# A change to a kernel

A Trainium2 kernel in raw Bass. Each change is traced through the code before it is run; then its result is given, and at the end why.

## The inputs

The reference program's inputs, by name, type and shape:

~~~text
L0_attn_x: float32 [16, 512, 128]
L0_attn_Wq: float32 [128, 128]
L0_attn_bq: float32 [128]
L0_attn_Wk: float32 [128, 128]
L0_attn_bk: float32 [128]
L0_attn_Wv: float32 [128, 128]
L0_attn_bv: float32 [128]
L0_attn_Wo: float32 [128, 128]
L0_attn_bo: float32 [128]
L0_ffn_gate_w: float32 [8, 128]
L0_ffn_w1: float32 [8, 512, 128]
L0_ffn_w2: float32 [8, 128, 512]
L0_ffn_w3: float32 [8, 512, 128]
~~~

## The kernel

This version passes the check below. Parts that the changes do not touch are left out, as marked.

~~~python
from contextlib import ExitStack
import numpy as np
import concourse.bass as bass
from concourse import mybir
P = 128
NB, L, D = 16, 512, 128
NH = 16
DK = D // NH
NT = NB * L
QC = L // P
HG = 4
NG = NH // HG
VW = 32
PARTS = 3
KR = PARTS * PARTS * DK
MR = 2
E, F = 8, 512
FC = F // P
HALVES = 2
TK = HALVES * P
REGION = NT + TK
FULL = 2 * NT // TK - (E - 1)
TILES = FULL + (2 * NT - FULL * TK) // P + E - 1
ROUTED = NB - 3
FIRST = 2 * ROUTED * L // TK - (E - 1)
ROW = 132
SKIP = 1 << 20
EPS = 1e-5
JITTER2 = 0.02
SCALE = float(1.0 / np.sqrt(np.float32(DK)))
BIG = 3.0e38
def layer(nc, xT, x, wqT, wkT, wvT, woT, bq, bk, bv, bo, gateT, w1T, w3T, w2T, out):
    f32, bf16, i32 = mybir.dt.float32, mybir.dt.bfloat16, mybir.dt.int32
    ALU, ACT, AXX = mybir.AluOpType, mybir.ActivationFunctionType, mybir.AxisListType.X
    parts_d = nc.dram_tensor("parts_d", [2, 2, PARTS, DK, NH * L], bf16).ap()
    y_d = nc.dram_tensor("y_d", [2 * NT, D], f32).ap()
    rows_d = nc.dram_tensor("rows_d", [E * REGION + E * TK, ROW], f32).ap()
# ... lines 38 to 41 left out
    with ctx:
        def sb(name, shape, dt=f32):
            return ctx.enter_context(nc.sbuf_tensor(name + "_sb", shape, dt))
        def sem(name):
            return ctx.enter_context(nc.semaphore(name))
        regions = [sb(f"region{n}", [P, E * F]) for n in range(4)]
        QS = [regions[n][:, :].bitcast(bf16).rearrange("p (h q) -> p h q", h=NH) for n in (0, 1)]
        KS = [regions[n][:, :].bitcast(bf16).rearrange("p (h q) -> p h q", h=NH) for n in (2, 3)]
        W1, W3, W2 = regions[0], regions[2], regions[1]
        pt_flat = [sb(f"probs{n}", [P, HG * QC * L]) for n in range(2)]
        PT = [t[:, :].rearrange("p (j c q) -> p j c q", j=HG, c=QC) for t in pt_flat]
# ... lines 53 to 59 left out
        ident = sb("ident", [P, P])
        upper = sb("upper", [P, P])
        ones = sb("ones", [P, P])
        full = [sb(f"full_{n}", [P, L]) for n in "qk"]
        qk_parts = [sb(f"{n}_parts", [P, PARTS, L], bf16) for n in "qk"]
        VE = [sb(f"values{n}", [P, QC, NH, VW]) for n in range(2)]
        notkey0 = sb("notkey0", [P, 1])
        rowmax = [sb(f"rowmax{n}", [P, HG * QC]) for n in range(2)]
        negmax = [sb(f"negmax{n}", [HG * QC, P]) for n in range(2)]
        negmax_parts = [sb(f"negmax_parts{n}", [HG * QC, MR, P], bf16) for n in range(2)]
        TN = sb("TN", [P, NG, L // VW, VW])
        recips = sb("recips", [P, 2, NG * QC * HG])
        T1, T2 = (sb(n, [P, NG, L // VW, DK]) for n in ("T1", "T2"))
        attn = sb("attn", [P, L // VW, NG, DK])
        attnT = sb("attnT", [D, L])
        attn_out = sb("attn_out", [P, QC, D])
# ... lines 76 to 81 left out
        LL = sb("logits", [P, 2, QC, E])
# ... lines 83 to 87 left out
        H = sb("H", [P, 2, QC, E])
# ... lines 89 to 100 left out
        XE = [sb(f"sent{n}", [P, QC, 2, ROW]) for n in range(2)]
# ... lines 102 to 113 left out
        def psum(name, banks):
            return ctx.enter_context(nc.psum_tensor(name, [P, banks, L], f32))
        mx_ps = [psum(f"mx_ps{n}", 2) for n in range(2)]
        ring_ps = [psum(f"ring_ps{n}", 1) for n in range(3)]
        acc_ps = psum("acc_ps", 1)
        def carve(n, at, words):
            return pt_flat[n][:, at:at + words]
        RING, YRING = 6, 3
        values_flat = VE[0][:, :, :, :].rearrange("p c h v -> p (c h v)")
        XG = [values_flat[:, n * HALVES * ROW:(n + 1) * HALVES * ROW].rearrange("p (w r) -> p w r", w=HALVES)
              for n in range(RING)]
        parts_flat = [t[:, :, :].rearrange("p t q -> p (t q)").bitcast(f32) for t in qk_parts]
        XGT = [parts_flat[1][:, n * TK:(n + 1) * TK] for n in range(2)]
        at = 0
        SG = [carve(0, at + n * FC * TK, FC * TK).rearrange("p (c q) -> p c q", c=FC) for n in range(2)]
        at += 2 * FC * TK
        HH = [carve(0, at + n * FC * TK, FC * TK).rearrange("p (c q) -> p c q", c=FC) for n in range(2)]
        at += 2 * FC * TK
        YO = [carve(0, at + n * TK, TK).rearrange("p (w d) -> p w d", w=HALVES) for n in range(YRING)]
        W1T, W3T = ([t[:, :] for t in ts] for ts in (xT_sb, full))
        up_ps, lin_ps = (mx_ps[n][:, :, :].rearrange("p k (c q) -> p (k c) q", q=TK) for n in range(2))
        xgt_ps, y_ps = ring_ps[0][:, 0, :], ring_ps[1][:, 0, :]
        def tile_by_expert(first, last):
            words = (last - first) * E
            return [parts_flat[0][0:1, n * words:(n + 1) * words].rearrange("p (t e) -> p t e", e=E) for n in range(2)]
        FRING = 5
        def carve3(n):
            return carve(1, n * L, L).rearrange("p (c d) -> p c d", c=QC)
# ... lines 142 to 146 left out
        s_ones, s_const_dve = sem("rows_of_ones"), sem("constants_dve")
# ... lines 148 to 150 left out
        s_k0_split, s_k0_step = sem("first_k_split"), sem("first_k_split_step")
        s_parts_stored = [sem(f"{n}_parts_stored") for n in "qk"]
        s_qk_loaded, UNIT_LOADS = [sem(f"qk_loaded{n}") for n in range(2 * NG)], 16 * 2 * PARTS
        s_v_step = sem("values_without_key0")
        s_mx_ready, s_mx_done = sem("mx_ready"), sem("mx_done")
        s_m_split, s_m_split_step = sem("m_split"), sem("m_split_step")
        s_m_loaded = [sem(f"m_loaded{n}") for n in range(2)]
        s_ring_ready, s_ring_done = sem("ring_ready"), sem("ring_done")
        s_pv_ready, s_acc_drained = sem("pv_ready"), sem("acc_drained")
        s_norm, s_at = sem("norm_step"), sem("attn_transposed")
        s_xb, s_ysum = sem("x_plus_bo"), sem("residual_sum")
        s_ln, s_rstd = sem("ln_step"), sem("rstd_done")
        s_xn = sem("xn_done")
# ... lines 164 to 178 left out
        UNITS, STEPS = NB * NG, 2 * QC
        PERIODS = range(-3 * NG, NB * NG)
        def is_unit(u):
            return 0 <= u < UNITS
        def is_seq(b):
            return 0 <= b < NB
        BEHIND = {(0, 5): ("px", -2), (1, 3): ("v", 1), (2, 2): ("wo", -1),
                  (3, 1): ("q", 3), (3, 4): ("xt", -1), (3, 5): ("k", 3), (3, 6): ("gl", -1)}
        ROUTE = {(0, 1): 0, (0, 2): 1, (0, 3): 2, (0, 4): 3, (1, 1): 4, (1, 6): 5}
        ring_at, ring_count = {}, 0
        for p in PERIODS:
            for k in range(STEPS):
                if is_unit(p):
                    ring_at["st", p, 2 * k] = ring_count
                    ring_at["st", p, 2 * k + 1] = ring_count + 1
                    ring_count += 2
                if k == 1 and is_unit(p + 1):
                    ring_at["mT", p + 1] = ring_count
                    ring_count += 1
                if (p % NG, k) in BEHIND:
                    name, off = BEHIND[p % NG, k]
                    if is_seq(p // NG + off):
                        ring_at[name, p // NG + off] = ring_count
                        ring_count += 1
        TAIL_RING = {(1, 1): ("px", NB - 2), (4, 0): ("wo", NB - 1), (9, 1): ("xt", NB - 1),
                     (11, 0): ("gl", NB - 1), (15, 1): ("px", NB - 1)}
        TAIL = ring_count
# ... lines 206 to 208 left out
        def bank_of(n):
            return ring_ps[n % 3 if n < TAIL else 2][:, 0, :]
        def qk_loaded(u):
            return s_qk_loaded[u % (2 * NG)], UNIT_LOADS * (u // (2 * NG) + 1)
        def split_no(b, which):
            return 2 * b + which - (b > 0)
        def split_done(b, which):
            return (s_k0_split, 1) if (b, which) == (0, 1) else (s_split, split_no(b, which) + 1)
        def halves(t):
            return HALVES if t < FULL else 1
        def rows_in(t):
            return s_xg[t % RING], 16 * (t // RING + 1)
        def rows_out(t):
            return s_y_out[t % YRING], 16 * sum(halves(n) for n in range(t % YRING, t + 1, YRING))
        def is_tile(t):
            return 0 <= t < TILES
        SPARE, SENT = 16, 16 * 2 * QC
        NORM, LN, RT, SENT_STEPS, OFFS = 6, 2 * QC, 20, 4, QC + 1
        block = ctx.enter_context(nc.Block())
        @block.sync
        def _(sp):
            def load_xT(b):
                if is_seq(b - 2):
                    sp.wait_ge(s_ring_ready, ring_at["v", b - 2] + 1)
                sp.dma_start(xT_sb[b % 2][:, :], xT[:, b * L:(b + 1) * L]).then_inc(s_xT[b % 2], 16)
            load_xT(0)
# ... lines 235 to 238 left out
            for j in range(HG):
                sp.dma_start(wo_sb[VW * j:VW * (j + 1), :],
                             woT.rearrange("(g j d) n -> j g d n", j=HG, d=DK)[j]).then_inc(s_weights, 16)
            sp.dma_start(bv_sb[:, :], bv.to_broadcast([P, D])).then_inc(s_weights, 16)
            sp.dma_start(bo_sb[:, :], bo.to_broadcast([P, D])).then_inc(s_weights, 16)
            def load_x(b):
                if is_seq(b - 1):
                    sp.wait_ge(s_ysum, b)
                sp.dma_start(x_sb[:, :, :], x_b[b]).then_inc(s_x, 16)
            def store_parts(b, which):
                sp.wait_ge(*split_done(b, which))
                if is_seq(b - 2):
                    for g in range(NG):
                        sp.wait_ge(*qk_loaded(NG * (b - 2) + g))
                sp.dma_start(parts_d[b % 2, which].rearrange("t d (h q) -> (d h) t q", q=L),
                             qk_parts[which][:, :, :]).then_inc(s_parts_stored[which], 16)
            def load_qk(u):
                b, g = divmod(u, NG)
                if g == 0:
                    sp.wait_ge(s_parts_stored[0], 16 * (b + 1))
                    sp.wait_ge(s_parts_stored[1], 16 * (b + 1))
                if is_unit(u - 2 * NG):
                    sp.wait_ge(s_ring_ready, ring_at["st", u - 2 * NG, 15] + 1)
                else:
                    sp.wait_ge(s_ones, b % 2 + 1)
                heads = slice(HG * g * L, HG * (g + 1) * L)
                stored_q, stored_k = (parts_d[b % 2, which][:, :, heads] for which in range(2))
                s_loaded = qk_loaded(u)[0]
                for a in range(PARTS):
                    rows = slice(PARTS * DK * a, PARTS * DK * (a + 1))
                    sp.dma_start(QS[b % 2][rows, HG * g:HG * (g + 1), :],
                                 stored_q[a].unsqueeze(1).to_broadcast([DK, PARTS, HG * L])).then_inc(s_loaded, 16)
                    sp.dma_start(KS[b % 2][rows, HG * g:HG * (g + 1), :],
                                 stored_k.rearrange("t d q -> d t q")).then_inc(s_loaded, 16)
            def move_negmax(u):
                b, g = divmod(u, NG)
                sp.wait_ge(s_m_split, u + 1)
                for t in range(MR):
                    sp.dma_start(QS[b % 2][KR + t:KR + t + 1, HG * g:HG * (g + 1), :]
                                 .rearrange("o h (c q) -> o (h c) q", c=QC),
                                 negmax_parts[u % 2][:, t, :]).then_inc(s_m_loaded[u % 2], 16)
            def load_weights(u, s_loaded, *weights):
                sp.wait_ge(s_ring_ready, ring_at["st", u, 15] + 1)
                words = slice(E * F // NG * (u % NG), E * F // NG * (u % NG + 1))
                for dst, src in weights:
                    sp.dma_start(dst[:, words], src[:, words]).then_inc(s_loaded, 16)
            for p in PERIODS:
                b, g = divmod(p, NG)
                if is_unit(p + 1):
                    move_negmax(p + 1)
                if g == 0 and is_seq(b - 1):
                    load_x(b - 1)
                if g == 1 and is_seq(b + 2):
                    store_parts(b + 2, 0)
                if g == 2:
                    if is_seq(b + 2):
                        store_parts(b + 2, 1)
                    if 0 < b + 3 < NB:
                        load_xT(b + 3)
                if is_unit(p + 6):
                    load_qk(p + 6)
                if UNITS - 2 * NG < p <= UNITS - NG:
                    load_weights(p - 1, s_w13, (W1, w1T), (W3, w3T))
                elif p > UNITS - NG:
                    load_weights(p - 1, s_w2, (W2, w2T))
            def pad_ends():
                sp.wait_ge(s_ends, 1)
                for e in range(E):
                    end = sp.value_load(end_i[0:1, e:e + 1], min_val=0, max_val=E * REGION - TK)
                    sp.dma_start(rows_d[bass.ds(end, TK), :].rearrange("(w p) r -> p w r", w=HALVES),
                                 padrow[:, :].unsqueeze(1).to_broadcast([P, HALVES, ROW])).then_inc(s_pad, 16)
# ... lines 310 to 330 left out
            def final_load(b):
                if b >= FRING:
                    sp.wait_ge(s_f_sum, b - FRING + 1)
                for s, rows in enumerate((Y0, Y1)):
                    sp.dma_start(rows[b % FRING], y_f[s, b]).then_inc(s_f_in[b % FRING], 16)
# ... lines 336 to 340 left out
        def _(pe):
            def ring_bank(*what):
                n = ring_at[what]
                if n >= 3:
                    pe.wait_ge(s_ring_done, n - 2 if n < TAIL else n)
                return bank_of(n)
            def maxima(u, k):
                b, g = divmod(u, NG)
                n = STEPS * u + k
                if n >= 2:
                    pe.wait_ge(s_mx_done, n - 1)
                if k == 0:
                    pe.wait_ge(*qk_loaded(u))
                h = HG * g + k // 2
                for i in range(2):
                    c = 2 * (k % 2) + i
                    last = nc.tensor.matmul(mx_ps[n % 2][:, i, :], QS[b % 2][0:KR, h, P * c:P * (c + 1)],
                                            KS[b % 2][0:KR, h, :], start=True, stop=True)
                last.then_inc(s_mx_ready, 1)
            def scores(u, i):
                b, g = divmod(u, NG)
                h, c = HG * g + i // QC, i % QC
                bank = ring_bank("st", u, i)
                if i == 0:
                    pe.wait_ge(s_m_loaded[u % 2], 16 * MR * (u // 2 + 1))
                nc.tensor.matmul(bank, KS[b % 2][0:KR + MR, h, P * c:P * (c + 1)],
                                 QS[b % 2][0:KR + MR, h, :], start=True, stop=True).then_inc(s_ring_ready, 1)
            def values(u, c):
                b, g = divmod(u, NG)
                if c == 0:
                    if u > 0:
                        pe.wait_ge(s_acc_drained, u)
                    pe.wait_ge(s_ring_done, ring_at["st", u, 15] + 1)
                    pe.wait_ge(s_v_step, 3 * (b + 1))
                for j in range(HG):
                    last = nc.tensor.matmul(acc_ps[VW * j:VW * (j + 1), 0, :], VE[b % 2][:, c, HG * g + j, :],
                                            PT[u % 2][:, j, c, :], start=(c == 0), stop=(c == QC - 1))
                if c == QC - 1:
                    last.then_inc(s_pv_ready, 1)
            def negmax_to_rows(u):
                bank = ring_bank("mT", u)
                pe.wait_ge(s_mx_done, STEPS * (u + 1))
                nc.tensor.transpose(bank[0:HG * QC, 0:P], rowmax[u % 2][:, :], ident[:, :])\
                  .then_inc(s_ring_ready, 1)
            def behind(name, b):
                bank = ring_bank(name, b)
                if name == "q":
                    pe.wait_ge(s_xT[b % 2], 16 * (b // 2 + 1))
                    last = nc.tensor.matmul(bank, wq_sb[:, :], xT_sb[b % 2][:, :], start=True, stop=True)
                elif name == "k":
                    last = nc.tensor.matmul(bank, wk_sb[:, :], xT_sb[b % 2][:, :], start=True, stop=True)
                elif name == "v":
                    if b == 0:
                        pe.wait_ge(s_weights, s_weights_last)
                        pe.wait_ge(s_const, 1)
                    for c in range(QC):
                        last = nc.tensor.matmul(bank[:, P * c:P * (c + 1)], xT_sb[b % 2][:, P * c:P * (c + 1)],
                                                wv_sb[:, :], start=True, stop=True)
                elif name == "wo":
                    pe.wait_ge(s_at, b + 1)
                    if b == 0:
                        pe.wait_ge(s_woh, 1)
                    for c in range(QC):
                        last = nc.tensor.matmul(bank[:, P * c:P * (c + 1)], attnT[:, P * c:P * (c + 1)],
                                                woh_sb[:, :], start=True, stop=True)
                elif name == "xt":
                    pe.wait_ge(s_xn, b + 1)
                    for c in range(QC):
                        last = nc.tensor.transpose(bank[:, P * c:P * (c + 1)], xn[:, c, :], ident[:, :])
                elif name == "gl":
                    pe.wait_ge(s_ring_done, ring_at["xt", b] + 1)
                    for c in range(QC):
                        last = nc.tensor.matmul(bank[:, E * c:E * (c + 1)], xnT[:, c, :], gate_sb[:, :],
                                                start=True, stop=True)
                elif name == "px":
                    pe.wait_ge(s_rt, RT * b + 12)
                    nc.tensor.matmul(bank[:, 0:QC * E], upper[:, :], Hs[:, :, :], start=True, stop=True)
                    last = nc.tensor.matmul(bank[:, QC * E:2 * QC * E], ones[:, :], Hs[:, :, :],
                                            start=True, stop=True)
                last.then_inc(s_ring_ready, 1)
            pe.wait_ge(s_weights_qk, s_weights_qk_last)
            for p in PERIODS:
                b, g = divmod(p, NG)
                for k in range(STEPS):
                    if is_unit(p):
                        scores(p, 2 * k)
                    if is_unit(p + 2):
                        maxima(p + 2, k)
                    if is_unit(p):
                        scores(p, 2 * k + 1)
                    if is_unit(p - 1) and k % 2 == 1:
                        values(p - 1, k // 2)
                    if k == 1 and is_unit(p + 1):
                        negmax_to_rows(p + 1)
                    if (g, k) in BEHIND:
                        name, off = BEHIND[g, k]
                        if is_seq(b + off):
                            behind(name, b + off)
            def tile_in(t):
                pe.wait_ge(*rows_in(t))
                for w in range(halves(t)):
                    last = nc.tensor.transpose(xgt_ps[:, TK * (t % 2) + P * w:TK * (t % 2) + P * (w + 1)],
                                               XG[t % RING][:, w, 0:P], ident[:, :])
                last.then_inc(s_xgt_ready, 1)
            def tile_up(t):
                pe.wait_ge(s_xgt, t + 1)
                pe.wait_ge(s_w_copied, 2 * t + 1)
                if t >= 1:
                    pe.wait_ge(s_silu, t)
                for c in range(FC):
                    n = P * halves(t)
                    last = nc.tensor.matmul(up_ps[:, c, 0:n], W1T[t % 2][:, P * c:P * (c + 1)], XGT[t % 2][:, 0:n],
                                            start=True, stop=True)
                last.then_inc(s_up, 1)
            def tile_lin(t):
                pe.wait_ge(s_w_copied, 2 * t + 2)
                if t >= 1:
                    pe.wait_ge(s_h, t)
                for c in range(FC):
                    n = P * halves(t)
                    last = nc.tensor.matmul(lin_ps[:, c, 0:n], W3T[t % 2][:, P * c:P * (c + 1)], XGT[t % 2][:, 0:n],
                                            start=True, stop=True)
                last.then_inc(s_lin, 1)
# ... lines 464 to 478 left out
            def beside(t, place):
                if t == 0:
                    for c in (0, 1) if place == 0 else (2, 3):
                        values(UNITS - 1, c)
                if (t, place) in TAIL_RING:
                    behind(*TAIL_RING[t, place])
            pe.wait_ge(s_tab_done, 1)
            pe.wait_ge(s_ring_done, TAIL)
            pe.wait_ge(s_mx_done, STEPS * UNITS)
            tile_in(0)
            for t in range(TILES + 1):
# ... lines 490 to 508 left out
        def _(act):
            act.wait_ge(s_weights_qk, s_weights_qk_last)
            def ring_bank(*what):
                act.wait_ge(s_ring_ready, ring_at[what] + 1)
                return bank_of(ring_at[what])
            def exp_chunk(u, i):
                if i == 0 and u >= 2:
                    act.wait_ge(s_pv_ready, u - 1)
                nc.scalar.activation(PT[u % 2][:, i // QC, i % QC, :], ring_bank("st", u, i),
                                     ACT.Exp, scale=SCALE).then_inc(s_ring_done, 1)
            def negmax_rows(u):
                if u >= 2:
                    act.wait_ge(s_m_split, u - 1)
                nc.scalar.activation(negmax[u % 2][:, :], ring_bank("mT", u)[0:HG * QC, 0:P], ACT.Copy)\
                  .then_inc(s_ring_done, 1)
            def behind(name, b):
                bank = ring_bank(name, b)
                if name in ("q", "k"):
                    which = int(name == "k")
                    if b > 0:
                        act.wait_ge(*split_done(b - 1, which))
                    done = nc.scalar.activation(full[which][:, :], bank, ACT.Identity, bias=(bq_sb, bk_sb)[which][:, 0:1])
                elif name == "v":
                    if b == 0:
                        act.wait_ge(s_weights, s_weights_last)
                        nc.scalar.activation(woh_sb[:, :], wo_sb[:, :], ACT.Copy, scale=0.5).then_inc(s_woh, 1)
                        act.wait_ge(s_const_dve, 10)
                    if b >= 2:
                        act.wait_ge(s_pv_ready, NG * (b - 1))
                    done = nc.scalar.activation(VE[b % 2][:, :, :, DK:2 * DK],
                                                bank.rearrange("p (c h d) -> p c h d", c=QC, h=NH), ACT.Copy)
                elif name == "wo":
                    if b > 0:
                        act.wait_ge(s_ysum, b)
                    done = nc.scalar.activation(attn_out[:, :, :], bank.rearrange("p (c d) -> p c d", c=QC), ACT.Copy)
                elif name == "xt":
                    done = nc.scalar.activation(xnT[:, :, :], bank.rearrange("p (c q) -> p c q", c=QC), ACT.Copy)
                elif name == "gl":
                    if b > 0:
                        act.wait_ge(s_rt, RT * b)
                    nc.scalar.activation(mags[:, :, :], bank[:, 0:QC * E].rearrange("p (c e) -> p c e", c=QC), ACT.Abs)
                    done = nc.scalar.activation(LL[:, 0, :, :],
                                                bank[:, 0:QC * E].rearrange("p (c e) -> p c e", c=QC), ACT.Copy)
                elif name == "px":
                    done = nc.scalar.activation(prefix[:, :, :, :], bank[:, 0:2 * QC * E]
                                                .rearrange("p (s c e) -> p s c e", s=2, c=QC), ACT.Copy)
                done.then_inc(s_ring_done, 1)
            def routing_exp(b):
                act.wait_ge(s_rt, RT * b + 8)
                nc.scalar.activation(expd[:, :, :, :], dist[:, :, :, :], ACT.Exp, scale=-1.0).then_inc(s_expd, 1)
            for p in PERIODS:
                b, g = divmod(p, NG)
                for k in range(STEPS):
                    if is_unit(p):
                        exp_chunk(p, 2 * k)
                        exp_chunk(p, 2 * k + 1)
                    if k == 1 and is_unit(p + 1):
                        negmax_rows(p + 1)
                    if (g, k) in BEHIND:
                        name, off = BEHIND[g, k]
                        if is_seq(b + off):
                            behind(name, b + off)
                    if (g, k) == (0, 4) and is_seq(b - 2):
                        routing_exp(b - 2)
            def copy_weights(t):
                if t >= 2:
                    act.wait_ge(s_lin, t - 1)
                if t == FIRST:
                    act.wait_ge(s_tab_done, 3)
                expert = act.value_load(woff_i[0:1, t:t + 1], min_val=0, max_val=(E - 1) * F)
                for to, held in ((W1T, W1), (W3T, W3)):
                    nc.scalar.activation(to[t % 2], held[:, bass.ds(expert, F)], ACT.Copy, scale=2.0)\
                      .then_inc(s_w_copied, 1)
            def tile_in(t):
                act.wait_ge(s_xgt_ready, t + 1)
                n = P * halves(t)
                nc.scalar.activation(XGT[t % 2][:, 0:n], xgt_ps[:, TK * (t % 2):TK * (t % 2) + n], ACT.Copy)\
                  .then_inc(s_xgt, 1)
            act.wait_ge(s_tab_done, 1)
            act.wait_ge(s_w13, 16 * 2 * NG)
            act.wait_ge(*split_done(NB - 1, 1))
            copy_weights(0)
            act.wait_ge(s_parts_stored[1], 16 * NB)
            tile_in(0)
            for t in range(TILES):
                if is_tile(t + 1):
                    copy_weights(t + 1)
                act.wait_ge(s_up, t + 1)
                if t == 0:
                    act.wait_ge(s_pv_ready, UNITS - 1)
                n = P * halves(t)
                nc.scalar.activation(SG[t % 2][:, :, 0:n], up_ps[:, :, 0:n], ACT.Silu).then_inc(s_silu, 1)
# ... lines 601 to 607 left out
            for b in range(NB):
                act.wait_ge(s_f_rstd, 4 * (b + 1))
                if b >= FRING:
                    act.wait_ge(s_f_stored[b % FRING], 16 * (b // FRING))
                for c in range(QC):
                    last = nc.scalar.activation(RES[b % FRING][:, c, :], sum_ps[b % 4][:, P * c:P * (c + 1)], ACT.Identity,
                                                scale=f_rstd[:, b % 2, c:c + 1], bias=f_shift[:, b % 2, c:c + 1])
                last.then_inc(s_f_norm, 1)
                act.wait_ge(s_f_norm, b + 1)
                nc.scalar.dma_start(out_f[b], RES[b % FRING]).then_inc(s_f_stored[b % FRING], 16)
        @block.vector
        def _(dve):
            V = nc.vector
            step_of = [0]
            def cst(ins):
                step_of[0] += 1
                ins.then_inc(s_const_dve, 1)
                dve.wait_ge(s_const_dve, step_of[0])
            two_ones = float(np.array([0x3F803F80], np.uint32).view(np.float32)[0])
            V.memset(regions[2][64:P, :], two_ones).then_inc(s_ones, 1)
            dve.wait_ge(s_ring_done, ring_at["k", 0] + 1)
            exact, parts = full[1], qk_parts[1]
            V.tensor_copy(parts[:, 0, :], exact[:, :]).then_inc(s_k0_step, 1)
            dve.wait_ge(s_k0_step, 1)
            V.tensor_tensor(exact[:, :], exact[:, :], parts[:, 0, :], ALU.subtract).then_inc(s_k0_step, 1)
            dve.wait_ge(s_k0_step, 2)
            V.tensor_copy(parts[:, 1, :], exact[:, :]).then_inc(s_k0_step, 1)
            dve.wait_ge(s_k0_step, 3)
            V.tensor_tensor(parts[:, 2, :], exact[:, :], parts[:, 1, :], ALU.subtract).then_inc(s_k0_split, 1)
            V.memset(regions[3][64:P, :], two_ones).then_inc(s_ones, 1)
            dve.wait_ge(s_const, 1)
# ... lines 639 to 642 left out
                cst(V.memset(VE[n][:, :, :, 2 * DK + 1], 1.0))
                cst(V.tensor_scalar(VE[n][:, 0, :, 2 * DK + 1], VE[n][:, 0, :, 2 * DK + 1], notkey0[:, 0:1],
                                    None, ALU.mult))
            def maxima(u, k):
                n = STEPS * u + k
                if k == 0 and u >= 2:
                    dve.wait_ge(s_ring_ready, ring_at["mT", u - 2] + 1)
                dve.wait_ge(s_mx_ready, n + 1)
                V.tensor_reduce(rowmax[u % 2][:, 2 * k:2 * k + 2], mx_ps[n % 2][:, :, :], axis=AXX, op=ALU.max,
                                negate=True).then_inc(s_mx_done, 1)
            def sums_by_query(u):
                b, g = divmod(u, NG)
                if g == 0 and b > 0:
                    dve.wait_ge(s_norm, NORM * b)
                dve.wait_ge(s_pv_ready, u + 1)
                V.transpose(TN[:, g, :, :].rearrange("p c v -> p (c v)"), acc_ps[:, 0, :]).then_inc(s_acc_drained, 1)
            SUMS = TN[:, :, :, :].rearrange("p g c v -> p (g c) v")
            z, z2 = SUMS[:, :, 2 * DK], SUMS[:, :, 2 * DK + 1]
            r1, r2 = recips[:, 0, :], recips[:, 1, :]
            def reciprocals(b):
                dve.wait_ge(s_acc_drained, NG * (b + 1))
                V.scalar_tensor_tensor(out=r2, in0=z, scalar=1e-9, in1=z2, op0=ALU.mult, op1=ALU.max)\
                 .then_inc(s_norm, 1)
                V.reciprocal(r1, z).then_inc(s_norm, 1)
                dve.wait_ge(s_norm, NORM * b + 1)
                V.reciprocal(r2, r2).then_inc(s_norm, 1)
            def attn_to_rows(b):
                dve.wait_ge(s_norm, NORM * (b + 1))
                if b > 0:
                    dve.wait_ge(s_ring_ready, ring_at["wo", b - 1] + 1)
                V.transpose(attnT[:, :], attn[:, :, :, :].rearrange("p c g d -> p (c g d)")).then_inc(s_at, 1)
            def ln_stats(b):
                dve.wait_ge(s_ysum, b + 1)
                for c in range(QC):
                    V.bn_stats(stats[:, c, :], ysum[:, c, :]).then_inc(s_ln, 1)
            def ln_moments(b):
                for c in range(QC):
                    dve.wait_ge(s_ln, LN * b + c + QC)
                    V.bn_aggr(meanvar[:, c, :], stats[:, c, :]).then_inc(s_ln, 1)
            def ln_apply(b):
                dve.wait_ge(s_rstd, 2 * (b + 1))
                if b > 0:
                    dve.wait_ge(s_ring_ready, ring_at["xt", b - 1] + 1)
                    dve.wait_ge(s_sent_step, SENT_STEPS * b)
                for c in range(QC):
                    last = V.tensor_scalar(xn[:, c, :], ysum[:, c, :], meanvar[:, c, 0:1], rstd[:, c:c + 1],
                                           ALU.subtract, ALU.mult)
                last.then_inc(s_xn, 1)
            H1, H2 = H[:, 0, :, :], H[:, 1, :, :]
            L1, L2 = LL[:, 0, :, :], LL[:, 1, :, :]
            def per_chunk(x):
                return x.unsqueeze(2).to_broadcast([P, QC, E])
            def per_choice(x):
                return x.unsqueeze(1).to_broadcast([P, 2, QC, E])
            def route(rb, part):
                par = rb % 2
                def rt(n):
                    dve.wait_ge(s_rt, RT * rb + n)
                def best(s, step):
                    V.tensor_reduce(top[:, s, :], LL[:, s, :, :], axis=AXX, op=ALU.max).then_inc(s_rt, 1)
                    rt(step + 1)
                    V.scalar_tensor_tensor(out=dist[:, s, :, :], in0=LL[:, s, :, :], scalar=-1.0,
                                           in1=per_chunk(top[:, s, :]), op0=ALU.mult, op1=ALU.add).then_inc(s_rt, 1)
                def first_of_best(s, step):
                    rt(step)
                    V.scalar_tensor_tensor(out=absl[:, :, :], in0=dist[:, s, :, :], scalar=0.0, in1=rev[:, :, :],
                                           op0=ALU.is_equal, op1=ALU.mult).then_inc(s_rt, 1)
                    rt(step + 1)
                    V.tensor_reduce(rank[:, :], absl[:, :, :], axis=AXX, op=ALU.max).then_inc(s_rt, 1)
                if part == 0:
                    dve.wait_ge(s_ring_done, ring_at["gl", rb] + 1)
                    best(0, 0)
                    first_of_best(0, 2)
# ... lines 716 to 756 left out
            def tb(ins):
                step_of_tab[0] += 1
                ins.then_inc(s_tab, 1)
                dve.wait_ge(s_tab, step_of_tab[0])
            cnt, tiles, cum, taken, move, upto, start = (tabc[:, n, :] for n in range(7))
            tile_no, expert, row0, woff = (tab[:, n, :] for n in range(4))
            def whole_tiles(n, rows):
                tb(V.tensor_copy(tabi[:, :], n))
                tb(V.tensor_scalar(tabi[:, :], tabi[:, :], rows.bit_length() - 1, None, ALU.logical_shift_right))
                tb(V.tensor_copy(tiles, tabi[:, :]))
            def running_sum():
                of, into = padded[:, 0, :], padded[:, 1, :]
                tb(V.tensor_copy(of[:, E:2 * E], tiles))
                for shift in (1, 2):
                    tb(V.tensor_tensor(into[:, E:2 * E], of[:, E:2 * E], of[:, E - shift:2 * E - shift], ALU.add))
                    of, into = into, of
                tb(V.tensor_tensor(cum, of[:, E:2 * E], of[:, E - 4:2 * E - 4], ALU.add))
            def tile_places(first, last):
                ge, gn = tile_by_expert(first, last)
                which = slice(first, last)
                no = tab[:, 4, 0:last - first]
                def by_tile(x):
                    return x.unsqueeze(1).to_broadcast([1, last - first, E])
# ... lines 780 to 786 left out
                tb(V.tensor_reduce(no, gn, axis=AXX, op=ALU.add))
            def tile_rows(first, last, rows):
                which = slice(first, last)
                no = tab[:, 4, 0:last - first]
                tb(V.tensor_tensor(no, tile_no[:, 0:last - first], no, ALU.add))
                tb(V.tensor_tensor(no, no, start[:, 0:1].to_broadcast([1, last - first]), ALU.add))
                tb(V.tensor_scalar(row0[:, which], expert[:, which], float(REGION), None, ALU.mult))
                tb(V.scalar_tensor_tensor(out=row0[:, which], in0=no, scalar=float(rows), in1=row0[:, which],
                                          op0=ALU.mult, op1=ALU.add))
                tb(V.tensor_copy(row0_i[:, which], row0[:, which]))
                tb(V.tensor_scalar(woff[:, which], expert[:, which], float(E - 1), float(F), ALU.min, ALU.mult))
                V.tensor_copy(woff_i[:, which], woff[:, which]).then_inc(s_tab_done, 1)
            def take(n):
                tb(V.tensor_scalar(upto, cum, float(n), None, ALU.min))
                tb(V.tensor_tensor(upto[:, 1:E], upto[:, 1:E], cum[:, 0:E - 1], ALU.subtract))
                tb(V.tensor_scalar(upto, upto, 0.0, None, ALU.max))
                tb(V.tensor_tensor(taken, taken, upto, ALU.add))
            def first_tables():
                dve.wait_ge(s_parts_stored[0], 16 * NB)
                dve.wait_ge(s_offs, OFFS * ROUTED + 1)
                tb(V.memset(padded[:, :, :], 0.0))
                tb(V.memset(taken, 0.0))
                tb(V.memset(start, 0.0))
                tb(V.tensor_tensor(cnt, offs[0:1, 0, :], eoff[0:1, :], ALU.subtract))
                whole_tiles(cnt, TK)
                running_sum()
                tile_places(0, FIRST)
                tile_rows(0, FIRST, TK)
                take(FIRST)
            def full_by_expert():
                tb(V.tensor_tensor(cnt, offs[0:1, QC, :], eoff[0:1, :], ALU.subtract))
                whole_tiles(cnt, TK)
                tb(V.tensor_tensor(tiles, tiles, taken, ALU.subtract))
                tb(V.tensor_copy(start, taken))
                running_sum()
            def rest_by_expert():
                tb(V.tensor_scalar_add(cnt, cnt, float(P - 1)))
                whole_tiles(cnt, P)
                tb(V.tensor_scalar(start, taken, float(HALVES), None, ALU.mult))
                tb(V.tensor_tensor(tiles, tiles, start, ALU.subtract))
                running_sum()
            for p in PERIODS:
                b, g = divmod(p, NG)
                for k in range(STEPS):
                    if k == 0 and is_unit(p - 2):
                        sums_by_query(p - 2)
                    if is_unit(p + 2):
                        maxima(p + 2, k)
                    if is_seq(b - 1):
                        if (g, k) == (1, 2):
                            reciprocals(b - 1)
                        elif (g, k) == (1, 7):
                            attn_to_rows(b - 1)
                        elif (g, k) == (2, 5):
                            ln_stats(b - 1)
# ... lines 842 to 925 left out
        def _(pool):
            G = nc.gpsimd
            step_of = [0]
            def cst(ins):
                step_of[0] += 1
                ins.then_inc(s_pool_const, 1)
                pool.wait_ge(s_pool_const, step_of[0])
# ... lines 933 to 948 left out
            cst(G.iota(tab[:, 0, :], pattern=[[1, TILES]], base=0, channel_multiplier=0,
                       allow_small_or_imprecise_dtypes=True))
            cst(G.memset(padrow[:, :], 0.0))
            cst(G.memset(padrow[:, D:D + 1].bitcast(i32), SKIP))
            G.memset(rank[:, :], 0.0).then_inc(s_const, 1)
            def split_negmax(u):
                pool.wait_ge(s_ring_done, ring_at["mT", u] + 1)
                if u >= 2:
                    pool.wait_ge(s_m_loaded[u % 2], 16 * MR * (u // 2))
                G.tensor_copy(negmax_parts[u % 2][:, 0, :], negmax[u % 2][:, :]).then_inc(s_m_split_step, 1)
                pool.wait_ge(s_m_split_step, u + 1)
                G.tensor_tensor(negmax_parts[u % 2][:, 1, :], negmax[u % 2][:, :], negmax_parts[u % 2][:, 0, :],
                                ALU.subtract).then_inc(s_m_split, 1)
            def split_qk(b, which):
                n = split_no(b, which)
                exact, parts = full[which], qk_parts[which]
                pool.wait_ge(s_ring_done, ring_at["qk"[which], b] + 1)
                if b > 0:
                    pool.wait_ge(s_parts_stored[which], 16 * b)
                G.tensor_copy(parts[:, 0, :], exact[:, :]).then_inc(s_split_step, 1)
                pool.wait_ge(s_split_step, 3 * n + 1)
                G.tensor_tensor(exact[:, :], exact[:, :], parts[:, 0, :], ALU.subtract).then_inc(s_split_step, 1)
                pool.wait_ge(s_split_step, 3 * n + 2)
                G.tensor_copy(parts[:, 1, :], exact[:, :]).then_inc(s_split_step, 1)
                pool.wait_ge(s_split_step, 3 * n + 3)
                G.tensor_tensor(parts[:, 2, :], exact[:, :], parts[:, 1, :], ALU.subtract).then_inc(s_split, 1)
            def values_without_key0(b):
                VEb = VE[b % 2]
                pool.wait_ge(s_ring_done, ring_at["v", b] + 1)
                if b == 0:
                    pool.wait_ge(s_weights, s_weights_last)
                G.tensor_tensor(VEb[:, :, :, 0:DK], VEb[:, :, :, DK:2 * DK],
                                bv_sb[:, :].rearrange("p (h d) -> p h d", h=NH).unsqueeze(1)
                                           .to_broadcast([P, QC, NH, DK]), ALU.add).then_inc(s_v_step, 1)
                pool.wait_ge(s_v_step, 3 * b + 1)
                G.tensor_scalar(VEb[:, 0, :, DK:2 * DK], VEb[:, 0, :, 0:DK], notkey0[:, 0:1], None,
                                ALU.mult).then_inc(s_v_step, 1)
                G.tensor_copy(VEb[:, 1:QC, :, DK:2 * DK], VEb[:, 1:QC, :, 0:DK]).then_inc(s_v_step, 1)
            def normalise(b):
                SUMS = TN[:, :, :, :].rearrange("p g c v -> p (g c) v")
                def by_head(t):
                    return t[:, :, :, :].rearrange("p g c d -> p (g c) d")
                def per_head(n):
                    return recips[:, n, :].unsqueeze(2).to_broadcast([P, NG * L // VW, DK])
# ... lines 993 to 1000 left out
            def add_bo(b):
                pool.wait_ge(s_x, 16 * (b + 1))
                if b == 0:
                    pool.wait_ge(s_weights, s_weights_last)
                G.tensor_tensor(x_sb[:, :, :], x_sb[:, :, :],
                                bo_sb[:, :].unsqueeze(1).to_broadcast([P, QC, D]), ALU.add).then_inc(s_xb, 1)
            def residual(b):
                pool.wait_ge(s_ring_done, ring_at["wo", b] + 1)
                pool.wait_ge(s_xb, b + 1)
                if b > 0:
                    pool.wait_ge(s_xn, b)
                G.tensor_tensor(ysum[:, :, :], attn_out[:, :, :], x_sb[:, :, :], ALU.add).then_inc(s_ysum, 1)
            def inverse_deviation(b):
                pool.wait_ge(s_ln, LN * (b + 1))
                if b > 0:
                    pool.wait_ge(s_xn, b)
                G.tensor_scalar(rstd[:, :], meanvar[:, :, 1], EPS, None, ALU.add).then_inc(s_rstd, 1)
                pool.wait_ge(s_rstd, 2 * b + 1)
                G.tensor_tensor(rstd[:, :], rstd[:, :], minushalf[:, :], ALU.pow).then_inc(s_rstd, 1)
            def send_x(b):
                pool.wait_ge(s_xn, b + 1)
                if b >= 2:
                    pool.wait_ge(s_scattered, SPARE + SENT * (b - 1))
                for s in range(2):
                    G.tensor_scalar(XE[b % 2][:, :, s, 0:D], xn[:, :, :], 0.5, None, ALU.mult).then_inc(s_sent_step, 1)
                G.tensor_copy(XE[b % 2][:, :, :, D].bitcast(i32).rearrange("p c s -> p s c"), dest[:, :, :])\
                 .then_inc(s_sent_step, 1)
                pool.wait_ge(s_sent_step, SENT_STEPS * b + 3)
                G.tensor_scalar(dest[:, :, :], dest[:, :, :], float(L), None, ALU.add).then_inc(s_sent_step, 1)
            def count_rows(b):
                pool.wait_ge(s_ring_done, ring_at["px", b] + 1)
                if b > 0:
                    pool.wait_ge(s_rt, RT * (b - 1) + 18)
                if b == ROUTED + 1:
                    pool.wait_ge(s_tab_done, 1)
                if b > 0:
                    pool.wait_ge(s_offs, OFFS * b)
                G.tensor_copy(offs[:, 0, :], offs[:, QC, :] if b > 0 else eoff[:, :]).then_inc(s_offs, 1)
                for c in range(QC):
                    pool.wait_ge(s_offs, OFFS * b + 1 + c)
                    G.tensor_tensor(offs[:, c + 1, :], offs[:, c, :], prefix[:, 1, c, :], ALU.add).then_inc(s_offs, 1)
            def scatter(b, s, chunks=range(QC)):
                pool.wait_ge(s_rt, RT * (b + 1))
                pool.wait_ge(s_sent_step, SENT_STEPS * (b + 1))
                for c in chunks:
                    G.indirect_dma_start(rows_d, bass.IndirectOffsetOnAxis(ap=pos[b % 2][:, s, c:c + 1], axis=0),
                                         XE[b % 2][:, c, s, :], None).then_inc(s_scattered, 16)
# ... lines 1048 to 1123 left out
_SHAPES = {
# ... lines 1125 to 1128 left out
def kernel(**inputs):
# ... lines 1130 to 1133 left out
    def by_element(t):
        return t.reshape(NH, DK, -1).swapaxes(0, 1).reshape(t.shape)
# ... lines 1136 to 1148 left out
    args = [nc.dram_tensor(k, list(_SHAPES[k]), mybir.dt.float32, kind="ExternalInput").ap() for k in _SHAPES]
    out = nc.dram_tensor("out", [NT, D], mybir.dt.float32, kind="ExternalOutput").ap()
# ... lines 1151 to 1154 left out
~~~

## The check

Each version is built for the chip and then run in the instruction-level simulator with its race detector on. The run must end, and the outputs must be finite and agree with the reference within bounds. A version can fail by a data race, a semaphore race, a deadlock, NaN or inf, wrong values, a read of memory that it has not written, or a refusal by the build. The simulator fills memory that was never written with NaN and refuses most reads of bytes that still belong to an earlier tile.

## Change 1, to the kernel above

~~~diff
--- before.py
+++ after.py
@@ -65,8 +65,8 @@
         VE = [sb(f"values{n}", [P, QC, NH, VW]) for n in range(2)]
         notkey0 = sb("notkey0", [P, 1])
         rowmax = [sb(f"rowmax{n}", [P, HG * QC]) for n in range(2)]
-        negmax = [sb(f"negmax{n}", [HG * QC, P]) for n in range(2)]
-        negmax_parts = [sb(f"negmax_parts{n}", [HG * QC, MR, P], bf16) for n in range(2)]
+        negmax_parts = [sb(f"negmax_parts{n}", [P, MR * HG * QC], bf16) for n in range(2)]
+        negmax_rows = [sb(f"negmax_rows{n}", [P, VW], bf16) for n in range(2)]
         TN = sb("TN", [P, NG, L // VW, VW])
         recips = sb("recips", [P, 2, NG * QC * HG])
         T1, T2 = (sb(n, [P, NG, L // VW, DK]) for n in ("T1", "T2"))
@@ -154,7 +154,8 @@
         s_v_step = sem("values_without_key0")
         s_mx_ready, s_mx_done = sem("mx_ready"), sem("mx_done")
         s_m_split, s_m_split_step = sem("m_split"), sem("m_split_step")
-        s_m_loaded = [sem(f"m_loaded{n}") for n in range(2)]
+        s_m_loaded, M_LOADS = [sem(f"m_loaded{n}") for n in range(2)], 16 * (P // VW)
+        s_m_turned = sem("m_turned")
         s_ring_ready, s_ring_done = sem("ring_ready"), sem("ring_done")
         s_pv_ready, s_acc_drained = sem("pv_ready"), sem("acc_drained")
         s_norm, s_at = sem("norm_step"), sem("attn_transposed")
@@ -192,9 +193,6 @@
                     ring_at["st", p, 2 * k] = ring_count
                     ring_at["st", p, 2 * k + 1] = ring_count + 1
                     ring_count += 2
-                if k == 1 and is_unit(p + 1):
-                    ring_at["mT", p + 1] = ring_count
-                    ring_count += 1
                 if (p % NG, k) in BEHIND:
                     name, off = BEHIND[p % NG, k]
                     if is_seq(p // NG + off):
@@ -272,11 +270,12 @@
                                  stored_k.rearrange("t d q -> d t q")).then_inc(s_loaded, 16)
             def move_negmax(u):
                 b, g = divmod(u, NG)
-                sp.wait_ge(s_m_split, u + 1)
-                for t in range(MR):
-                    sp.dma_start(QS[b % 2][KR + t:KR + t + 1, HG * g:HG * (g + 1), :]
-                                 .rearrange("o h (c q) -> o (h c) q", c=QC),
-                                 negmax_parts[u % 2][:, t, :]).then_inc(s_m_loaded[u % 2], 16)
+                sp.wait_ge(s_m_turned, u + 1)
+                for at in range(0, P, VW):
+                    sp.dma_start(QS[b % 2][KR:KR + MR, HG * g:HG * (g + 1), :]
+                                 .rearrange("t h (c q) -> t (h c) q", c=QC)[:, :, at:at + VW],
+                                 negmax_rows[u % 2][at:at + VW, :])\
+                      .then_inc(s_m_loaded[u % 2], 16)
             def load_weights(u, s_loaded, *weights):
                 sp.wait_ge(s_ring_ready, ring_at["st", u, 15] + 1)
                 words = slice(E * F // NG * (u % NG), E * F // NG * (u % NG + 1))
@@ -284,8 +283,6 @@
                     sp.dma_start(dst[:, words], src[:, words]).then_inc(s_loaded, 16)
             for p in PERIODS:
                 b, g = divmod(p, NG)
-                if is_unit(p + 1):
-                    move_negmax(p + 1)
                 if g == 0 and is_seq(b - 1):
                     load_x(b - 1)
                 if g == 1 and is_seq(b + 2):
@@ -297,6 +294,8 @@
                         load_xT(b + 3)
                 if is_unit(p + 6):
                     load_qk(p + 6)
+                if is_unit(p + 1):
+                    move_negmax(p + 1)
                 if UNITS - 2 * NG < p <= UNITS - NG:
                     load_weights(p - 1, s_w13, (W1, w1T), (W3, w3T))
                 elif p > UNITS - NG:
@@ -362,7 +361,7 @@
                 h, c = HG * g + i // QC, i % QC
                 bank = ring_bank("st", u, i)
                 if i == 0:
-                    pe.wait_ge(s_m_loaded[u % 2], 16 * MR * (u // 2 + 1))
+                    pe.wait_ge(s_m_loaded[u % 2], M_LOADS * (u // 2 + 1))
                 nc.tensor.matmul(bank, KS[b % 2][0:KR + MR, h, P * c:P * (c + 1)],
                                  QS[b % 2][0:KR + MR, h, :], start=True, stop=True).then_inc(s_ring_ready, 1)
             def values(u, c):
@@ -377,11 +376,6 @@
                                             PT[u % 2][:, j, c, :], start=(c == 0), stop=(c == QC - 1))
                 if c == QC - 1:
                     last.then_inc(s_pv_ready, 1)
-            def negmax_to_rows(u):
-                bank = ring_bank("mT", u)
-                pe.wait_ge(s_mx_done, STEPS * (u + 1))
-                nc.tensor.transpose(bank[0:HG * QC, 0:P], rowmax[u % 2][:, :], ident[:, :])\
-                  .then_inc(s_ring_ready, 1)
             def behind(name, b):
                 bank = ring_bank(name, b)
                 if name == "q":
@@ -430,8 +424,6 @@
                         scores(p, 2 * k + 1)
                     if is_unit(p - 1) and k % 2 == 1:
                         values(p - 1, k // 2)
-                    if k == 1 and is_unit(p + 1):
-                        negmax_to_rows(p + 1)
                     if (g, k) in BEHIND:
                         name, off = BEHIND[g, k]
                         if is_seq(b + off):
@@ -516,11 +508,6 @@
                     act.wait_ge(s_pv_ready, u - 1)
                 nc.scalar.activation(PT[u % 2][:, i // QC, i % QC, :], ring_bank("st", u, i),
                                      ACT.Exp, scale=SCALE).then_inc(s_ring_done, 1)
-            def negmax_rows(u):
-                if u >= 2:
-                    act.wait_ge(s_m_split, u - 1)
-                nc.scalar.activation(negmax[u % 2][:, :], ring_bank("mT", u)[0:HG * QC, 0:P], ACT.Copy)\
-                  .then_inc(s_ring_done, 1)
             def behind(name, b):
                 bank = ring_bank(name, b)
                 if name in ("q", "k"):
@@ -562,8 +549,6 @@
                     if is_unit(p):
                         exp_chunk(p, 2 * k)
                         exp_chunk(p, 2 * k + 1)
-                    if k == 1 and is_unit(p + 1):
-                        negmax_rows(p + 1)
                     if (g, k) in BEHIND:
                         name, off = BEHIND[g, k]
                         if is_seq(b + off):
@@ -646,10 +631,15 @@
             def maxima(u, k):
                 n = STEPS * u + k
                 if k == 0 and u >= 2:
-                    dve.wait_ge(s_ring_ready, ring_at["mT", u - 2] + 1)
+                    dve.wait_ge(s_m_split, u - 1)
                 dve.wait_ge(s_mx_ready, n + 1)
                 V.tensor_reduce(rowmax[u % 2][:, 2 * k:2 * k + 2], mx_ps[n % 2][:, :, :], axis=AXX, op=ALU.max,
                                 negate=True).then_inc(s_mx_done, 1)
+            def turn_maxima(u):
+                dve.wait_ge(s_m_split, u + 1)
+                if u >= 2:
+                    dve.wait_ge(s_m_loaded[u % 2], M_LOADS * (u // 2))
+                V.transpose(negmax_rows[u % 2][:, :], negmax_parts[u % 2][:, :]).then_inc(s_m_turned, 1)
             def sums_by_query(u):
                 b, g = divmod(u, NG)
                 if g == 0 and b > 0:
@@ -832,6 +822,8 @@
                         sums_by_query(p - 2)
                     if is_unit(p + 2):
                         maxima(p + 2, k)
+                    if k == 3 and is_unit(p + 1):
+                        turn_maxima(p + 1)
                     if is_seq(b - 1):
                         if (g, k) == (1, 2):
                             reciprocals(b - 1)
@@ -952,13 +944,13 @@
             cst(G.memset(padrow[:, D:D + 1].bitcast(i32), SKIP))
             G.memset(rank[:, :], 0.0).then_inc(s_const, 1)
             def split_negmax(u):
-                pool.wait_ge(s_ring_done, ring_at["mT", u] + 1)
+                first, rest = (negmax_parts[u % 2][:, HG * QC * t:HG * QC * (t + 1)] for t in range(MR))
+                pool.wait_ge(s_mx_done, STEPS * (u + 1))
                 if u >= 2:
-                    pool.wait_ge(s_m_loaded[u % 2], 16 * MR * (u // 2))
-                G.tensor_copy(negmax_parts[u % 2][:, 0, :], negmax[u % 2][:, :]).then_inc(s_m_split_step, 1)
+                    pool.wait_ge(s_m_turned, u - 1)
+                G.tensor_copy(first, rowmax[u % 2][:, :]).then_inc(s_m_split_step, 1)
                 pool.wait_ge(s_m_split_step, u + 1)
-                G.tensor_tensor(negmax_parts[u % 2][:, 1, :], negmax[u % 2][:, :], negmax_parts[u % 2][:, 0, :],
-                                ALU.subtract).then_inc(s_m_split, 1)
+                G.tensor_tensor(rest, rowmax[u % 2][:, :], first, ALU.subtract).then_inc(s_m_split, 1)
             def split_qk(b, which):
                 n = split_no(b, which)
                 exact, parts = full[which], qk_parts[which]
~~~

### Trace

1. Hunks in order.
 - Buffers: `negmax` goes; `negmax_parts` becomes two `[128, 32]` bf16; new `negmax_rows`, two `[128, 32]` bf16.
 - Semaphores: `M_LOADS` = 16*4 = 64; new `s_m_turned`.
 - Ring: the `"mT"` entries go, so ring numbers and `TAIL` shrink.
 - `move_negmax`: four DMAs, waiting on `s_m_turned`; the call moves after `load_qk(p + 6)`.
 - PE: `scores` waits 64 per use; `negmax_to_rows` goes. ACT: `negmax_rows` goes.
 - DVE: `maxima` waits `s_m_split`; new `turn_maxima` at k == 3.
 - Pool: `split_negmax` reads `rowmax`, waits `s_mx_done` and `s_m_turned`.

2. Space. The old pairs took 2*512 + 2*512 bytes per partition; the new take 2*64 + 2*64. SBUF shrinks by 1792 bytes, and one semaphore is added.

3. Layout. Does the block transpose put each value in the right row? `rowmax[:, 2*k + i]` holds head k//2, chunk 2*(k%2)+i, so the column is 4*h + c. `first` takes columns 0..15, `rest` 16..31. The Trainium skill's Vector page says the DVE transposes 32×32 blocks independently. Hence `negmax_rows[at + 16t + 4h + c, j]` = part t of query `P*c + at + j`. The DMA destination is `[2, 16, 32]`: t on partitions 72 and 73, (h c) with step 128, q from `at`. Source row 16t + 4h + c meets destination (t, 4h + c). Check t=1, h=2, c=3, at=64: source partition 64+27, destination partition 73, column 1024+384+64. Correct.

4. Is that DMA legal? The sides are `[2,16,32]` and `[32,32]`, 1024 elements each. On both sides only dim 0 steps partitions, as the skill's DMA page demands: the destination's (h c) moves inside one row, and the source's 32 rows are dim 0. Differing shapes already occur in `wo_sb[VW * j:...]`, `[32,128]` from `[4,8,128]`. The innermost run is 64 bytes on both sides. Operands close.

5. Engine operands. `V.transpose` reads and writes SBUF bf16, same dtype, 128 by 32: four blocks. Pool reads f32 `rowmax` and bf16 `first` and writes bf16; all in SBUF. The same split of value and remainder is now applied before the transpose, so the numbers match.

6. `rowmax` lifetime. Pool's `s_mx_done >= STEPS*(u+1)`: u=0 waits 8, u=1 waits 16, all eight reductions of u. Both Pool reads end before `s_m_split` = u+1, the second waiting for the first through `s_m_split_step`. DVE's next writer, u+2, waits `s_m_split >= u+1`. For u=2 that is 1, for u=40 it is 39. Ordered.

7. `negmax_parts` lifetime. Written at u after `s_m_turned >= u-1`, so turn u-2 has read it (u=2: 1). Turn u waits `s_m_split >= u+1`, covering both halves. Every one of the 32 columns is written before the transpose.

8. `negmax_rows` and the loads. Turn u waits `M_LOADS*(u//2)` on parity u%2: u=2 waits 64, u=63 waits 64*31 = 1984. That is every load of u-2. Could loads of u+2 help meet the PE's wait for u? They come only after turn u+2, which waited for the full 64*(u//2+1); so no partial counts mix. The four loads of a unit share a semaphore but the wait takes all 64.

9. QS rows 72..73. Move u overwrites what scores u-8 read. SP ran `load_qk(u)` in period u-6, which waited `ring_at["st", u-8, 15] + 1`; move u is issued later on the same sequencer. `maxima` reads only `0:KR`. The KS ones rows are untouched. `load_weights` still follows `move_negmax` in a period and waits for score 15 of its unit, so its rows do not collide.

10. Ring numbering. Construction order is st 2k, st 2k+1, then BEHIND. PE issues scores 2k, scores 2k+1, behind; ACT drains in the same order. With n≥3 waiting n-2, the item three back in the bank has been drained. Tail banks still follow `s_ring_done >= TAIL`.

11. Waits lost with the removed blocks. PE lost `s_mx_done`; `maxima` waits n-1, and `STEPS * UNITS` follows the loop before `mx_ps` is reused. ACT lost `s_m_split`; of its other writes, these have their own: `full` by `split_done`, `VE` by `s_pv_ready`, `attn_out` by `s_ysum`, `mags` by `s_rt`. `prefix` depends on `s_rt` at 12 of b, after route b-1; the full chain to `count_rows` runs through lines left out. Pool lost `s_ring_done` of mT; `split_qk`, `values_without_key0`, `count_rows` and `residual` each wait on their own ring item. DVE lost `s_ring_ready`; `attn_to_rows` and `ln_apply` keep explicit ones.

12. Deadlock on SP: does the moved call wait behind something needing it? In period p, `load_qk(p+6)` waits scores p-2. `load_xT(b+3)` at g=2 waits `"v", b+1`, issued by PE in period 4b+1. `load_x(b-1)` waits the residual of b-2, fed by wo in period 4b-2. Move p+1 is needed only by period p+1. First trip: p=-1 does `load_qk(5)` (waits `s_ones` 2), then move 0. At p=2: store k of sequence 2, load_qk(8) waits 48 stored and scores 0, then move 3.

13. `store_parts(b+2, 1)` now precedes move 4b+3. Its K came from ACT in period 4b-1, so Pool has about three periods to split it before scores 4b+3. ACT's next k write, in period 4b+3 at k=5, needs that split as well. The Pool loop is left out, so its call site cannot be confirmed; the printed lines show no cycle.

14. Deadlock on DVE. `turn_maxima(p+1)` after `maxima(p+2, 3)` waits Pool's split p+1, whose inputs were reduced in period p-1. PE can go on to k=5 meanwhile (`maxima` k=6 needs k=4), so ACT items through k=4 still reach Pool. A cycle would need Pool to wait on a later DVE step before its split. The old split became possible after ring item k=1, which suggests an early place; that loop is left out too. `s_m_loaded` for p-1 came before scores p-1, so that wait is past. At p=62, turn 63 runs and SP moves 63.

15. Weighing: layout, counts, lifetimes and ring order all close. The riskiest new access is the transpose into `negmax_rows` while older loads may read it, closed by `dve.wait_ge(s_m_loaded[u % 2], M_LOADS * (u // 2))`. The remaining doubt is a hang through Pool's unseen order. The forecast is that the version should pass.

Verdict before the run: it passes the check (chance of passing: 80 in 100).

### Result

The version passed the check. It also gave the right result on a Trainium2 chip.

## Why change 1 passed

A near version was refused by the build:

~~~text
AssertionError: Cannot rearrange SBTensorHandle or PSumTensorHandle across different partitions
  line 1145, in kernel: layer(nc, *args, out)
  line 226, in layer: @block.sync
  line 287, in _: move_negmax(p + 1)
  line 277, in move_negmax: negmax_parts[u % 2][at:at + HG * QC, :, :].rearrange("n t q -> t n q"))\
~~~

From that version to this one (the hunks that bear on the fault; 5 others are left out):

~~~diff
--- before.py
+++ after.py
@@ -65,7 +65,7 @@
         VE = [sb(f"values{n}", [P, QC, NH, VW]) for n in range(2)]
         notkey0 = sb("notkey0", [P, 1])
-        rowmax = [sb(f"rowmax{n}", [P, VW]) for n in range(2)]
-        negmax = [sb(f"negmax{n}", [P, VW]) for n in range(2)]
-        negmax_parts = [sb(f"negmax_parts{n}", [P, MR, VW], bf16) for n in range(2)]
+        rowmax = [sb(f"rowmax{n}", [P, HG * QC]) for n in range(2)]
+        negmax_parts = [sb(f"negmax_parts{n}", [P, MR * HG * QC], bf16) for n in range(2)]
+        negmax_rows = [sb(f"negmax_rows{n}", [P, VW], bf16) for n in range(2)]
         TN = sb("TN", [P, NG, L // VW, VW])
         recips = sb("recips", [P, 2, NG * QC * HG])
@@ -271,9 +271,9 @@
             def move_negmax(u):
                 b, g = divmod(u, NG)
-                sp.wait_ge(s_m_split, u + 1)
+                sp.wait_ge(s_m_turned, u + 1)
                 for at in range(0, P, VW):
                     sp.dma_start(QS[b % 2][KR:KR + MR, HG * g:HG * (g + 1), :]
                                  .rearrange("t h (c q) -> t (h c) q", c=QC)[:, :, at:at + VW],
-                                 negmax_parts[u % 2][at:at + HG * QC, :, :].rearrange("n t q -> t n q"))\
+                                 negmax_rows[u % 2][at:at + VW, :])\
                       .then_inc(s_m_loaded[u % 2], 16)
             def load_weights(u, s_loaded, *weights):
@@ -610,6 +610,4 @@
                 dve.wait_ge(s_const_dve, step_of[0])
             two_ones = float(np.array([0x3F803F80], np.uint32).view(np.float32)[0])
-            for n in range(2):
-                cst(V.memset(rowmax[n][:, :], 0.0))
             V.memset(regions[2][64:P, :], two_ones).then_inc(s_ones, 1)
             dve.wait_ge(s_ring_done, ring_at["k", 0] + 1)
@@ -825,5 +823,5 @@
                     if is_unit(p + 2):
                         maxima(p + 2, k)
-                    if k == 0 and is_unit(p + 1):
+                    if k == 3 and is_unit(p + 1):
                         turn_maxima(p + 1)
                     if is_seq(b - 1):
~~~

The riskiest point is moving the maxima into partitions `KR:KR + MR` of `QS`, since part t must change from a place along the free dimension to a partition. Here `V.transpose(negmax_rows[u % 2][:, :], negmax_parts[u % 2][:, :])` does it. Columns 0 to 15 hold `first` and 16 to 31 `rest`, so after the 32×32 block transpose source partition at + 16t + 4h + c holds part t of that head and chunk. The DMA source is then plain `negmax_rows[u % 2][at:at + VW, :]`: 32 partitions in dim 0, matching the destination's `[2, 16, 32]` order.

The near version transposed first and split afterwards, leaving t as a free dimension. Its source needed `.rearrange("n t q -> t n q")`, which puts partitions behind t. The build's message refuses exactly that expression: "Cannot rearrange SBTensorHandle or PSumTensorHandle across different partitions". The rule comes from the message; the Trainium skill's DMA page supports it, stating that an SBUF-side pattern takes its partition from dim 0 only.

Reuse of `negmax_rows` is closed by `dve.wait_ge(s_m_loaded[u % 2], M_LOADS * (u // 2))`, and of `rowmax` by `dve.wait_ge(s_m_split, u - 1)`.

The trace in hindsight. The forecast was right. Steps 3 and 4 decided it: the row map, and partitions stepping in dim 0 alone on both sides of the load.

The two waits named in step 12 recount correctly: unit 5 belongs to sequence 1, so `s_ones` 2 is right, and `16 * (b + 1)` for b=2 gives 48.

Steps 13 and 14 rested on Pool's left-out call order, and step 11 partly on the left-out `route`. The pass and the chip run settle the hang doubt for this schedule.

When a change moves SBUF data by DMA between the free dimension and partitions, check that each SBUF side steps partitions in dim 0 alone, and that the source's rows come in the destination's order.
